# A change to a kernel

A Trainium2 kernel in raw Bass. Each change is traced through the code before it is run; then its result is given, and at the end why.

## The inputs

From the reference program:

~~~python
kernel_name = 'mk_decoder_postln_d1_seqx_r4_be45d5'
~~~

The reference program's inputs, by name, type and shape:

~~~text
x: float32 [16, 256, 256]
ctx_1024: float32 [16, 256, 256]
mask_BxS2_bk0: bool [16, 256]
L0_attn_W_in: float32 [2064, 256]
L0_attn_b_in: float32 [2064]
L0_attn_in_ln_w: float32 [256]
L0_attn_in_ln_b: float32 [256]
L0_attn_W_out: float32 [256, 512]
L0_attn_out_ln_w: float32 [256]
L0_attn_out_ln_b: float32 [256]
L0_attn_smear_factor: float32 [16]
L0_attn_log_scale: float32 [16]
L0_xattn_g1: float32 [256]
L0_xattn_b1: float32 [256]
L0_xattn_g2: float32 [256]
L0_xattn_b2: float32 [256]
L0_xattn_Wq: float32 [256, 1024]
L0_xattn_Wkv: float32 [256, 2048]
L0_xattn_Wout: float32 [1024, 256]
L0_ffn_Wr: float32 [256, 8]
L0_ffn_br: float32 [8]
L0_ffn_W1: float32 [8, 256, 1024]
L0_ffn_b1: float32 [8, 1024]
L0_ffn_W2: float32 [8, 1024, 256]
L0_ffn_b2: float32 [8, 256]
~~~

## The kernel

This version passes the check below. Parts that the changes do not touch are left out, as marked.

~~~python
from contextlib import ExitStack
import numpy as np
import concourse.bass as bass
from concourse import mybir
F32 = mybir.dt.float32
F32R = mybir.dt.float32r
U8 = mybir.dt.uint8
I32 = mybir.dt.int32
U32 = mybir.dt.uint32
ALU = mybir.AluOpType
ACT = mybir.ActivationFunctionType
AX_X = mybir.AxisListType.X
P = 128
B, S, D = 16, 256, 256
TC = S // P
KC = D // P
EPS = 1e-5
HEADS = 16
DH_A = 32
D_EXP = HEADS * DH_A
EC = D_EXP // P
HPC = P // DH_A
# ... lines 23 to 25 left out
INNER = HEADS * DH_X
XC = INNER // P
N_KEYS = 2 * S
NC = N_KEYS // P
PX_RING = 8
X_SCALE = 1.0 / float(np.sqrt(DH_X))
MASKED = -1.0e30
E, F, TOP = 8, 1024, 2
T = B * S
# ... lines 35 to 48 left out
class Signal:
    def __init__(self, sem, per, start=None):
        self.sem, self.per = sem, per
        self.start = per if start is None else start
    def at(self, b, n):
# ... lines 54 to 60 stand in the diff
    with stack:
        def sem(name):
            return stack.enter_context(nc.semaphore(name))
        def sig(name, per, start=None):
            return Signal(sem(name), per, start)
        def keep(name, shape, dt=F32):
            return stack.enter_context(nc.sbuf_tensor(name, shape, dt))
        passed = {e: sem(f"passed_{e}") for e in ("pool", "dve", "sp")}
        ident = keep("ident", [P, P])
        gates = keep("gates", [P, B + 1, TC, TOP])
        counts = keep("counts", [P, E])
        with ExitStack() as inner:
            def half(name, shape):
                return inner.enter_context(nc.sbuf_tensor(name, shape, F32))
            vx = half("x_vx", [P, NC, INNER])
            pt = half("x_pt", [P, PX_RING, N_KEYS])
            wkv_s = vx[:].rearrange("p (k h) n -> p k (h n)", k=KC)
            wq_s = pt[:, 0:KC * INNER // N_KEYS, :].rearrange("p (k h) n -> p k (h n)", k=KC)
            wox = half("wox", [P, XC, D])
            wr_s = half("wr_s", [P, KC, E])
            col = half("col", [P, 28])
# ... lines 82 to 96 stand in the diff
        def bank(name):
            return stack.enter_context(nc.psum_tensor(name, [P, 512], F32))
        win_s = wkv_s
        win_hi = sb("win_hi", [P, KC, 4 * D_EXP], F32R)
        win_lo = sb("win_lo", [P, KC, 4 * D_EXP], F32R)
# ... lines 102 to 106 left out
        onw, onb = row[:, 0:256], row[:, 256:512]
# ... lines 108 to 110 left out
        q_scale = sb("q_scale", [P, EC])
        q_bias = sb("q_bias", [P, EC])
# ... lines 113 to 118 left out
        x_raw = sb("x_raw", [P, TC, D])
        zx = sb("zx", [P, TC, D])
        xn_t = sb("xn_t", [P, KC, S])
        xn_hi = sb("xn_hi", [P, KC, S], F32R)
        xn_lo = sb("xn_lo", [P, KC, S], F32R)
# ... lines 124 to 131 left out
        q_hi = sb("q_hi", [P, EC, S], F32R)
        q_lo = sb("q_lo", [P, EC, S], F32R)
        k_hi = sb("k_hi", [P, EC, S], F32R)
        k_lo = sb("k_lo", [P, EC, S], F32R)
# ... lines 136 to 141 stand in the diff
        prob = sb("prob", [P, PROB_RING, 3 * P])
        low = sb("low", [P, HEADS, TC])
        den = sb("den", [P, HEADS, TC])
        rden = sb("rden", [P, EC, TC])
        rden_wide = sb("rden_wide", [P, TC, EC, DH_A])
        scaled_silu = sb("scaled_silu", [P, S])
# ... lines 148 to 156 stand in the diff
        mv = sb("mv", [P, len(LNS), TC, 2])
        var_eps = sb("var_eps", [P, len(LNS), TC])
        rstd = sb("rstd", [P, len(LNS), TC])
        proj = [bank(f"proj{i}") for i in range(2)]
        score = [bank(f"score{i}") for i in range(2)]
        ptb = [bank(f"ptb{i}") for i in range(2)]
        av = [bank(f"av{i}") for i in range(2)]
# ... lines 164 to 172 stand in the diff
            apart_ = [sig(f"{name}{n}", max(k for k, g in zip(NTH, (0, 1, 1)) if g == n)) for n in range(2)]
# ... lines 174 to 180 stand in the diff
        pos_steps, p_half_ready = sig("pos_steps", 4), sig("p_half_ready", 2)
        q_split, k_split = sig("q_split", 2), sig("k_split", 2)
        out_used = sig("out_used", 1)
        silu_ready = sig("silu_ready", 1, 0)
        score_filled, score_taken = sig("score_filled", HEADS), sig("score_taken", HEADS)
# ... lines 186 to 191 stand in the diff
        N_CONSTS, N_VCONSTS, N_IN, N_LATE = 10, 8 + KC, 16 * (9 + 2 * EC), 16 * 4
        xn_hi_ready, xn_split = sig("xn_hi_ready", 1), sig("xn_split", 1)
        def gate_columns(w, k):
# ... lines 195 to 200 stand in the diff
            def rows_of(nb):
                return x[nb].rearrange("(c p) d -> p c d", p=P)
            def pass_wait(s, value):
                sp.wait_ge(s.sem, value)
                sp.sem_inc(passed["sp"], 1)
            def spread_to(parts, g, sources):
# ... lines 207 to 230 stand in the diff
            w_in_rows = w_in_t.rearrange("(k p) n -> p k n", p=P)
            sp.dma_start(win_s, w_in_rows[:, :, 0:4 * D_EXP]).then_inc(in_weights, 16)
            sp.dma_start(win_y[:], w_in_rows[:, :, 4 * D_EXP:W_COLS]).then_inc(in_weights, 16)
            sp.dma_start(x_again[:], rows_of(0)).then_inc(again_loaded.sem, 16)
            sp.wait_ge(consts, N_CONSTS)
            sp.dma_start(list_dram[0:JUNK, :].rearrange("(p n) a -> p (n a)", p=P), no_token[:].rearrange("p n a -> p (n a)")).then_inc(list_zeroed, 16)
# ... lines 237 to 244 stand in the diff
            sp.dma_start(wr_s[:], wr.rearrange("(k p) n -> p k n", p=P)).then_inc(late_weights, 16)
# ... lines 246 to 259 stand in the diff
            sp.wait_ge(x_loaded.sem, x_loaded.at(B, 16))
            for g in range(HPC):
                sp.wait_ge(parts_loaded[g].sem, parts_loaded[g].at(B - 1, parts_loaded[g].per))
        @block.gpsimd
        def _(pool):
            pool.memset(ident[:], 0.0).then_inc(consts, 1)
# ... lines 266 to 281 left out
            def reciprocal_root(b, ln):
                pool.wait_ge(stats_ready[ln].sem, stats_ready[ln].at(b, NTH[ln]))
                pool.sem_inc(passed["pool"], 1)
                pool.tensor_scalar(var_eps[:, ln, :], mv[:, ln, :, 1], EPS, None, ALU.add).then_inc(var_ready[ln].sem, 1)
                pool.wait_ge(var_ready[ln].sem, var_ready[ln].at(b, NTH[ln]))
                pool.tensor_tensor(rstd[:, ln, :], var_eps[:, ln, :], minus_half[:], ALU.pow).then_inc(rstd_ready[ln].sem, 1)
            def low_q(b):
                for n in range(2):
                    m = slice(2 * n, 2 * n + 2)
                    f = QP + n
                    pool.wait_ge(proj_taken[f % 2].sem, proj_taken[f % 2].at(b, f // 2 + 1))
                    pool.tensor_tensor(q_lo[:, m, :], q_t[:, m, :], q_hi[:, m, :].bitcast(F32), ALU.subtract).then_inc(q_split.sem, 1)
            def low_k(b):
                for n in range(2):
                    m = slice(2 * n, 2 * n + 2)
                    pool.wait_ge(k_hi_ready.sem, k_hi_ready.at(b, n + 1))
# ... lines 298 to 324 stand in the diff
            for hh in range(HPC):
                act.dma_start(smls[DH_A * hh:DH_A * (hh + 1), :],
                              heads_rows[hh:hh + 1, 0:2 * EC].broadcast_to([DH_A, 2 * EC])).then_inc(in_weights, 16)
# ... lines 328 to 338 left out
            def taken(ins, f):
                ins.then_inc(proj_taken[f % 2].sem, 1)
            def filled(b, f):
                act.wait_ge(proj_filled.sem, proj_filled.at(b, f + 1))
            def exps(b, u):
# ... lines 344 to 349 left out
            def take_transposed(b, u):
                act.wait_ge(pt_filled.sem, pt_filled.at(b, u + 1))
                act.wait_ge(av_done.sem, av_done.at(b, u // EC - 1))
                nc.scalar.copy(pt[:, u % PT_RING, :], ptb[u % 2][:, 0:3 * P]).then_inc(pt_taken[u % 2].sem, 1)
            def take_xt(b):
                filled(b, XT)
                for k in range(KC):
                    ins = nc.scalar.activation(xn_t[:, k, :], proj[XT % 2][:, k * S:(k + 1) * S], ACT.Identity,
                                               bias=inb[:, k:k + 1], scale=inw[:, k:k + 1])
                taken(ins, XT)
                act.wait_ge(proj_taken[XT % 2].sem, proj_taken[XT % 2].at(b, XT // 2 + 1))
                nc.scalar.copy(xn_hi[:], xn_t[:]).then_inc(xn_hi_ready.sem, 1)
# ... lines 362 to 380 stand in the diff
                for i in range(2):
                    m = 2 * n + i
                    ins = nc.scalar.activation(k_prev[:, m, 1:S + 1], proj[f % 2][:, i * S:(i + 1) * S], ACT.Identity,
                                               bias=bk[:, m:m + 1], scale=smear[:, m:m + 1])
                ins.then_inc(k_prev_ready.sem, 1)
            def high_k(b, n):
                f = KP + n
                act.wait_ge(proj_taken[f % 2].sem, proj_taken[f % 2].at(b, f // 2 + 1))
                nc.scalar.copy(k_hi[:, 2 * n:2 * n + 2, :], k_t[:, 2 * n:2 * n + 2, :]).then_inc(k_hi_ready.sem, 1)
            def tanh_p(b, n):
                f = PP + n
                act.wait_ge(p_half_ready.sem, p_half_ready.at(b, n + 1))
                act.wait_ge(silu_ready.sem, silu_ready.at(b, 1))
                for i in range(2):
                    m = 2 * n + i
                    ins = nc.scalar.activation(p_tanh[:, m, :], proj[f % 2][:, i * S:(i + 1) * S], ACT.Tanh,
                                               bias=half_bp[:, m:m + 1], scale=0.5)
                taken(ins, f)
            def take_output(c):
                def part(b):
                    filled(b, WO + c)
                    act.wait_ge(out_used.sem, out_used.at(b - 1, 1))
                    taken(nc.scalar.copy(out_s[:, c, :], proj[(WO + c) % 2][:, 0:D]), WO + c)
                return part
            def projections(b):
# ... lines 406 to 432 stand in the diff
        def _(dve):
            def apart(signal, value):
                dve.wait_ge(signal.sem, value)
                dve.sem_inc(passed["dve"], 1)
            def filled(b, f):
                dve.wait_ge(proj_filled.sem, proj_filled.at(b, f + 1))
            def taken(ins, f):
# ... lines 440 to 445 stand in the diff
                ins = dve.tensor_copy(q_parts[3 * DH_A:P, g, :, :],
                                      own_rows[3 * DH_A:P, g, :].unsqueeze(2).broadcast_to([P - 3 * DH_A, EC, S]))
# ... lines 448 to 450 left out
            dve.tensor_scalar(unsmear[:], smear[:], -0.5, 0.5, ALU.mult, ALU.add).then_inc(consts_v, 1)
            dve.tensor_scalar(q_scale[:], q_scale[:], 1.0 / float(np.sqrt(DH_A)), None, ALU.mult).then_inc(consts_v, 1)
# ... lines 453 to 460 left out
            dve.tensor_scalar(smear[:], smear[:], 0.5, 0.5, ALU.mult, ALU.add)
            dve.tensor_tensor(q_bias[:], bq, q_scale[:], ALU.mult)
            dve.tensor_tensor(k_prev[:, :, 0], unsmear[:], bk, ALU.mult).then_inc(consts_v, 1)
            for k in range(KC):
                dve.wait_ge(consts_a, 2 + k + 1)
# ... lines 466 to 480 stand in the diff
                ins.then_inc(half_stats[ln].sem, 1)
                apart(half_stats[ln], half_stats[ln].at(b, NTH[ln]))
                for c in range(TC):
                    ins = dve.bn_aggr(mv[:, ln, c, :], stat[:, ln, c, :])
                ins.then_inc(stats_ready[ln].sem, 1)
            def normalise(ln, out, src, c):
                return dve.tensor_scalar(out, src, mv[:, ln, c, 0:1], rstd[:, ln, c:c + 1], ALU.subtract, ALU.mult)
# ... lines 488 to 506 stand in the diff
                dve.tensor_copy(pos_parts[0:HEADS, :], pos[:]).then_inc(pos_steps.sem, 1)
                dve.wait_ge(pos_steps.sem, pos_steps.at(b, 3))
                dve.tensor_tensor(pos_parts[32:32 + HEADS, :], pos[:], pos_parts[0:HEADS, :].bitcast(F32),
                                  ALU.subtract).then_inc(pos_steps.sem, 1)
            def take_k(b, n):
# ... lines 512 to 521 left out
            def half_p(b, n):
# ... lines 523 to 529 left out
            def gate(b, g):
                if g == 0:
                    filled(b, WO + 1)
                dve.wait_ge(gated.sem, gated.at(b, g))
                dve.wait_ge(av_done.sem, av_done.at(b, g + 1))
# ... lines 535 to 547 stand in the diff
                dve.wait_ge(proj_taken[f % 2].sem, proj_taken[f % 2].at(b - 1, f // 2 + 1))
                dve.scalar_tensor_tensor(out=silu_p, in0=p_tanh[:], scalar=1.0, in1=p_half[:],
                                         op0=ALU.add, op1=ALU.mult).then_inc(silu_ready.sem, 1)
            def masked_scores(b, u):
                apart(pt_filled, pt_filled.at(b, u - PROB_RING + 1))
# ... lines 553 to 558 left out
            def one_over_sums(b, g):
                dve.wait_ge(exp_ready.sem, exp_ready.at(b, EC * (g + 1)))
                dve.reciprocal(rden[:], den[:, EC * g:EC * (g + 1), :]).then_inc(rden_known.sem, 1)
            def widen(b, g):
                dve.wait_ge(rden_known.sem, rden_known.at(b, g + 1))
                dve.wait_ge(av_done.sem, av_done.at(b, g))
                dve.tensor_copy(rden_wide[:], rden[:].rearrange("p m c -> p c m").unsqueeze(3).broadcast_to([P, TC, EC, DH_A])).then_inc(rden_ready.sem, 1)
            def out_stats(b):
# ... lines 567 to 629 stand in the diff
                pe.wait_ge(proj_taken[f % 2].sem, proj_taken[f % 2].at(b, f // 2))
                return proj[f % 2]
            def in_sbuf(b, f):
                pe.wait_ge(proj_taken[f % 2].sem, proj_taken[f % 2].at(b, f // 2 + 1))
# ... lines 634 to 645 left out
            def x_transposed(b):
                bk_ = free(b, XT)
                pe.wait_ge(zx_ready.sem, zx_ready.at(b, 1))
                for k in range(KC):
                    for c in range(TC):
                        ins = transpose(bk_[:, k * S + c * P:k * S + (c + 1) * P], zx[:, c, k * P:(k + 1) * P], ident[:])
                full(ins)
            def project_y(b):
                bk_ = free(b, YP)
                in_sbuf(b, XT)
# ... lines 656 to 662 stand in the diff
                if i == 1:
                    full(ins)
            def chunks_of(f0, col0):
                return [lambda b, m=m: chunk(b, f0 + m // 2, m % 2, col0 + m * P) for m in range(EC)]
# ... lines 667 to 670 left out
            def scores(b, u):
# ... lines 672 to 678 left out
                ins.then_inc(score_filled.sem, 1)
            def transposes(b, u):
                pe.wait_ge(pt_taken[u % 2].sem, pt_taken[u % 2].at(b, u // 2))
                pe.wait_ge(exp_ready.sem, exp_ready.at(b, u + 1))
                for i in range(3):
                    ins = transpose(ptb[u % 2][:, i * P:(i + 1) * P], prob[:, u % PROB_RING, i * P:(i + 1) * P], ident[:])
# ... lines 685 to 692 stand in the diff
                    transpose(av[g % 2][:, S + c * P:S + (c + 1) * P], rden_wide[:, c, :, :].rearrange("p m d -> p (m d)"), ident[:])
                for k in range(2):
                    pe.wait_ge(pt_taken[k].sem, pt_taken[k].at(b, 2 * g + 2))
# ... lines 696 to 702 left out
            def output(c):
                def part(b):
                    pe.wait_ge(gated.sem, gated.at(b - 1, HPC))
                    bk_ = free(b, WO + c)
                    full(project(bk_[:, 0:D], lambda k: gated_t[:, k, c * P:(c + 1) * P], lambda k: wo[:, k, :], EC))
                return part
            for g in range(HPC):
                ins = matmul(av[g // 2][:, (g % 2) * S:(g % 2 + 1) * S], ident[:], causal[:], start=True, stop=True)
            ins.then_inc(av_done.sem, 1)
            for m in range(EC):
# ... lines 713 to 750 stand in the diff
                part(B)
def cross_phase(nc, sem, passed, sig, ctx_in, mask, x1_dram, x2_dram, list_dram, ident, vx, pt, wq_s, wkv_s, wox, wr_s, col, row,
                gates, counts):
    FILLS = 26
# ... lines 755 to 759 left out
    LNS = LN_LAT, LN_CTX, LN_X2 = range(3)
    UNITS = 2 * HEADS
    PROB_RING = 6
    QUADS = HEADS // 4
    with ExitStack() as stack:
        def sb(name, shape, dt=F32):
            return stack.enter_context(nc.sbuf_tensor("x_" + name, shape, dt))
        def bank(name):
            return stack.enter_context(nc.psum_tensor("x_" + name, [P, 512], F32))
        def signal(name, per, start=None):
# ... lines 770 to 772 left out
        before = sb("before", [P, P])
# ... lines 774 to 792 left out
        q_hi = sb("q_hi", [P, XC, S], F32R)
        q_lo = sb("q_lo", [P, XC, S], F32R)
        whole = sb("whole", [P, WHOLES, 2 * S])
        k_hi = sb("k_hi", [P, XC, N_KEYS], F32R)
        k_lo = sb("k_lo", [P, XC, N_KEYS], F32R)
        prob = sb("prob", [P, PROB_RING, N_KEYS])
        low = sb("low", [P, UNITS])
        den = sb("den", [P, UNITS])
# ... lines 801 to 806 left out
        mv = sb("mv", [P, len(LNS), TC, 2])
        var_eps = sb("var_eps", [P, len(LNS), TC])
        rstd = sb("rstd", [P, len(LNS), TC])
# ... lines 810 to 829 left out
        proj = [bank(f"proj{i}") for i in range(2)]
# ... lines 831 to 835 left out
        again_loaded, x2_stored = signal("again_loaded", 16, 0), signal("x2_stored", 16)
        scattered, scatter_over = signal("scattered", 16 * TC * TOP, 0), signal("scatter_over", 1)
        mask_ready = signal("mask_ready", 1)
        residual_ready = signal("residual_ready", 1)
        NTH = (1, 2, 1)
# ... lines 841 to 843 left out
        half_stats, stats_ready, var_ready, rstd_ready = (
            norm_signals(name) for name in ("half_stats", "stats_ready", "var_ready", "rstd_ready"))
        zlat_ready, zctx_ready, x2_ready = signal("zlat_ready", 1), signal("zctx_ready", 1), signal("x2_ready", 1)
        proj_filled = signal("proj_filled", FILLS)
        proj_taken = [signal(f"proj_taken{i}", FILLS // 2) for i in range(2)]
# ... lines 849 to 851 left out
        score_filled, score_taken = signal("score_filled", UNITS), signal("score_taken", UNITS)
        exp_ready, prob_ready = signal("exp_ready", UNITS), signal("prob_ready", HEADS)
        rden_ready = signal("rden_ready", HEADS)
        pt_filled = signal("pt_filled", UNITS)
        pt_taken = [signal(f"pt_taken{i}", HEADS) for i in range(2)]
        av_done = signal("av_done", XC)
# ... lines 858 to 875 left out
            def pass_wait(s, value):
                sp.wait_ge(s.sem, value)
                sp.sem_inc(passed["sp"], 1)
# ... lines 879 to 994 left out
            def taken(ins, f):
                ins.then_inc(proj_taken[f % 2].sem, 1)
            def filled(b, f):
                act.wait_ge(proj_filled.sem, proj_filled.at(b, f + 1))
            def exps(b, u):
                act.wait_ge(score_taken.sem, score_taken.at(b, u + 1))
                slot = prob[:, u % PROB_RING, :]
                nc.scalar.activation(slot, slot, ACT.Exp, bias=low[:, u:u + 1], scale=-1.0,
                                     accum_out=den[:, u:u + 1]).then_inc(exp_ready.sem, 1)
            def take_transposed(b, u):
                act.wait_ge(pt_filled.sem, pt_filled.at(b, u + 1))
                act.wait_ge(av_done.sem, av_done.at(b, u // 4 - 1))
                nc.scalar.copy(pt[:, u % PX_RING, :], ptb[u % 2][:, :]).then_inc(pt_taken[u % 2].sem, 1)
# ... lines 1008 to 1037 left out
            def take_v(b, f, n, half):
                filled(b, f)
                last = (b, XC // 2) if half == 0 else (b - 1, XC)
                act.wait_ge(av_done.sem, av_done.at(*last))
                taken(nc.scalar.copy(vx[:, n, 512 * half:512 * (half + 1)], proj[f % 2][:, :]), f)
            def part(n):
                return lambda b: high_part(b, n)
# ... lines 1045 to 1083 left out
            def filled(b, f):
                dve.wait_ge(proj_filled.sem, proj_filled.at(b, f + 1))
            def taken(ins, f):
                ins.then_inc(proj_taken[f % 2].sem, 1)
# ... lines 1088 to 1107 left out
            def normalise(ln, out, src, c):
                return dve.tensor_scalar(out, src, mv[:, ln, c, 0:1], rstd[:, ln, c:c + 1], ALU.subtract, ALU.mult)
# ... lines 1110 to 1142 left out
            def take_v(b, f, n, half):
                filled(b, f)
                last = (b, XC // 2) if half == 0 else (b - 1, XC)
                dve.wait_ge(av_done.sem, av_done.at(*last))
                taken(dve.tensor_copy(vx[:, n, 512 * half:512 * (half + 1)], proj[f % 2][:, :]), f)
# ... lines 1148 to 1214 left out
            def part(n):
                return lambda b: take_part(b, n)
# ... lines 1217 to 1261 left out
            def in_sbuf(b, f):
                pe.wait_ge(proj_taken[f % 2].sem, proj_taken[f % 2].at(b, f // 2 + 1))
# ... lines 1264 to 1426 left out
        def sb(name, shape, dt=F32):
            return stack.enter_context(nc.sbuf_tensor(name, shape, dt))
        def bank(name):
            return stack.enter_context(nc.psum_tensor(name, [P, 512], F32))
        def sig(name, per, start=None):
            return Signal(sem(name), per, RING * per if start is None else start)
# ... lines 1433 to 1517 left out
            def pass_wait(s, value):
                if not (isinstance(value, int) and value <= 0):
                    sp.wait_ge(s.sem, value)
                    sp.sem_inc(passed["sp"], 1)
# ... lines 1522 to 1877 left out
    smear, scale = a("L0_attn_smear_factor"), a("L0_attn_log_scale")
# ... lines 1879 to 1909 left out
~~~

## The check

Each version is built for the chip and then run in the instruction-level simulator with its race detector on. The run must end, and the outputs must be finite and agree with the reference within bounds. A version can fail by a data race, a semaphore race, a deadlock, NaN or inf, wrong values, a read of memory that it has not written, or a refusal by the build. The simulator fills memory that was never written with NaN and refuses most reads of bytes that still belong to an earlier tile.

## Change 1, to the kernel above

~~~diff
--- before.py
+++ after.py
@@ -54,7 +54,7 @@
         return b * self.per + (self.start + n)
 def decoder_layer(nc, x, ctx_in, mask, w_in_t, w_out_t, wq, wkv, wout, cols, rows, heads_rows, y_bias, wr,
                   w1, b1, w2, b2, out):
-    x1_dram = nc.dram_tensor("x1_rows", (T + S, D), F32).ap()
+    x1_dram = nc.dram_tensor("x1_rows", (T + 2 * S, D), F32).ap()
     x2_dram = nc.dram_tensor("x2_rows", (T + S, D), F32).ap()
     list_dram = nc.dram_tensor("expert_list", (LIST, ENTRY), I32).ap()
     stack = ExitStack()
@@ -82,15 +82,16 @@
             row = half("row", [P, 2 * D + E])
             self_phase(nc, sem, passed, sig, x, w_in_t, w_out_t, wq, wkv, wout, wr, cols, rows, heads_rows, y_bias, x1_dram,
                        list_dram, ident, wq_s, wkv_s, wox, wr_s, col, row, pt[:, KC * INNER // N_KEYS:, :])
-            cross_phase(nc, sem, passed, sig, ctx_in, mask, x1_dram, x2_dram, list_dram, ident, vx, pt, wq_s, wkv_s, wox, wr_s, col,
+            cross_phase(nc, sem, passed, sig, ctx_in, mask, x1_dram[S:T + 2 * S, :], x2_dram, list_dram, ident, vx, pt, wq_s, wkv_s, wox, wr_s, col,
                         row, gates, counts)
         expert_phase(nc, sem, passed, w1, b1, w2, b2, x2_dram, list_dram, out, ident, gates, counts)
 def self_phase(nc, sem, passed, sig, x, w_in_t, w_out_t, wq, wkv, wout, wr, cols, rows, heads_rows, y_bias, x1_dram, list_dram,
                ident, wq_s, wkv_s, wox, wr_s, col, row, spare):
     FILLS = 12
-    XT, YP, QP, WO, KP, PP, VP = 0, 1, 2, 4, 6, 8, 10
+    XT, YP, KP, QP, WO, PP, VP = 0, 1, 2, 4, 6, 8, 10
     LNS = LN_X, LN_OUT, LN_RES = range(3)
-    PROB_RING, PT_RING = 6, 2 * EC
+    PROB_RING, PT_RING = 4, 2 * EC
+    LAG = 3
     with ExitStack() as stack:
         def sb(name, shape, dt=F32):
             return stack.enter_context(nc.sbuf_tensor(name, shape, dt))
@@ -136,6 +137,7 @@
         q_parts = sb("q_parts", [P, HPC, EC, S], F32R)
         k_parts = sb("k_parts", [P, HPC, EC, S], F32R)
         v_a = sb("v_a", [P, TC, D_EXP])
+        v_next = sb("v_next", [P, TC, D_EXP])
         p_tanh = sb("p_tanh", [P, EC, S])
         p_half = sb("p_half", [P, EC, S])
         silu_p, gated_t = (spare[:, 2 * n:2 * n + 2, :].rearrange("p (m h) (i s) -> p (m h i) s", h=2, i=2) for n in range(2))
@@ -148,9 +150,7 @@
         bv_row = sb("bv_row", [P, D_EXP])
         pt = sb("pt", [P, PT_RING, 3 * P])
         x_again = sb("x_again", [P, TC, D])
-        x_res = sb("x_res", [P, TC, D])
         out_s = sb("out_s", [P, TC, D])
-        centred = sb("centred", [P, TC, D])
         res1 = sb("res1", [P, TC, D])
         x1 = sb("x1", [P, TC, D])
         stat = sb("stat", [P, len(LNS), TC, 6])
@@ -164,9 +164,9 @@
         in_weights, late_weights = sem("in_weights"), sem("late_weights")
         consts, consts_v, consts_a = sem("consts"), sem("consts_v"), sem("consts_a")
         list_zeroed, bias_spread = sem("list_zeroed"), sem("bias_spread")
-        x_loaded, again_loaded = sig("x_loaded", 16), sig("again_loaded", 16, 0)
+        x_loaded, again_loaded = sig("x_loaded", 16), sig("again_loaded", 16)
         parts_loaded = [sig(f"parts_loaded{g}", 16 * 8) for g in range(HPC)]
-        x1_stored = sig("x1_stored", 16)
+        x1_stored = sig("x1_stored", 16, 32)
         residual_ready = sig("residual_ready", 1)
         NTH = (1, 1, 2)
         def norm_signals(name):
@@ -174,7 +174,7 @@
             return [apart_[g] for g in (0, 1, 1)]
         half_stats, stats_ready, var_ready, rstd_ready = (
             norm_signals(name) for name in ("half_stats", "stats_ready", "var_ready", "rstd_ready"))
-        zx_ready, x_res_ready, x1_ready = sig("zx_ready", 1), sig("x_res_ready", 1), sig("x1_ready", 1)
+        zx_ready, x_res_ready, x1_ready = sig("zx_ready", 1), sig("x_res_ready", 1), sig("x1_ready", 1, 2)
         proj_filled = sig("proj_filled", FILLS)
         proj_taken = [sig(f"proj_taken{i}", FILLS // 2) for i in range(2)]
         k_prev_ready, k_hi_ready = sig("k_prev_ready", 2), sig("k_hi_ready", 2)
@@ -186,6 +186,7 @@
         exp_ready, rden_ready = sig("exp_ready", HEADS), sig("rden_ready", HPC)
         rden_known = sig("rden_known", HPC)
         gate_scaled = sig("gate_scaled", HPC)
+        v_ready = sig("v_ready", TC)
         pt_filled = sig("pt_filled", HEADS)
         pt_taken = [sig(f"pt_taken{i}", HEADS // 2) for i in range(2)]
         av_done, gated = sig("av_done", HPC), sig("gated", HPC)
@@ -195,6 +196,8 @@
             return w[:, k, 3 * D_EXP:4 * D_EXP].rearrange("p (g m d) -> p g m d", g=HPC, m=EC)
         def gate_columns_of(w, k):
             return w[:, k, 3 * D_EXP:4 * D_EXP].rearrange("p (m g d) -> p g m d", g=HPC, m=EC)
+        def unit(b, n):
+            return (b, n) if n >= 0 else (b - 1, n + HEADS)
         block = stack.enter_context(nc.Block())
         @block.sync
         def _(sp):
@@ -207,24 +210,25 @@
                 for place, src in enumerate(sources):
                     sp.dma_start(parts[DH_A * place:DH_A * (place + 1), g, :, :].bitcast(F32),
                                  src[DH_A * g:DH_A * (g + 1), :, :].bitcast(F32)).then_inc(parts_loaded[g].sem, 16)
-            def spread_q_and_pos(b, g):
+            def spread(b, g):
+                if g == 0:
+                    sp.wait_ge(pos_steps.sem, pos_steps.at(b, 4))
                 sp.wait_ge(score_filled.sem, score_filled.at(b, EC * g + EC))
-                spread_to(q_parts, g, (q_hi, q_lo, q_hi))
                 for n in range(2):
                     sp.dma_start(k_parts[3 * DH_A + n * HEADS:3 * DH_A + (n + 1) * HEADS, g, :, :].bitcast(F32),
                                  pos_parts[32 * n:32 * n + HEADS, :].bitcast(F32).unsqueeze(1).broadcast_to([HEADS, EC, S])).then_inc(parts_loaded[g].sem, 16)
-            def spread_early(b):
-                sp.wait_ge(q_split.sem, q_split.at(b, 2))
-                sp.wait_ge(pos_steps.sem, pos_steps.at(b, 4))
-                for g in range(HPC - 1):
-                    spread_q_and_pos(b, g)
-                sp.wait_ge(k_split.sem, k_split.at(b, 2))
-                for g in range(HPC - 1):
-                    spread_to(k_parts, g, (k_hi, k_hi, k_lo))
-            def spread_last(b):
-                g = HPC - 1
-                spread_q_and_pos(b, g)
+                if g == 0:
+                    sp.wait_ge(k_split.sem, k_split.at(b, 2))
                 spread_to(k_parts, g, (k_hi, k_hi, k_lo))
+                if g == 0:
+                    sp.wait_ge(q_split.sem, q_split.at(b, 2))
+                spread_to(q_parts, g, (q_hi, q_lo, q_hi))
+            def store_x1(b):
+                pass_wait(x1_ready, x1_ready.at(b, 1))
+                sp.dma_start(x1_dram.rearrange("(b c p) d -> b p c d", c=TC, p=P)[b + 1], x1[:]).then_inc(x1_stored.sem, 16)
+            def load_again(b, batch):
+                pass_wait(residual_ready, residual_ready.at(b - 1, 1))
+                sp.dma_start(x_again[:], rows_of(batch)).then_inc(again_loaded.sem, 16)
             sp.dma_start(x_raw[:], rows_of(0)).then_inc(x_loaded.sem, 16)
             sp.dma_start(col[:], cols).then_inc(in_weights, 16)
             sp.dma_start(row[:], rows.broadcast_to([P, rows.shape[1]])).then_inc(in_weights, 16)
@@ -237,8 +241,8 @@
             sp.wait_ge(zx_ready.sem, zx_ready.at(-1, 1))
             sp.dma_start(x_raw[:], rows_of(1)).then_inc(x_loaded.sem, 16)
             sp.wait_ge(consts_v, N_VCONSTS)
-            spread_early(-1)
-            spread_last(-1)
+            for g in range(HPC):
+                spread(-1, g)
             sp.dma_start(wkv_s, wkv.rearrange("(k p) n -> p k n", p=P)).then_inc(late_weights, 16)
             sp.dma_start(wq_s, wq.rearrange("(k p) n -> p k n", p=P)).then_inc(late_weights, 16)
             sp.dma_start(wox[:], wout.rearrange("(m p) n -> p m n", p=P)).then_inc(late_weights, 16)
@@ -246,14 +250,14 @@
             with sp.Fori(0, B) as b:
                 pass_wait(zx_ready, zx_ready.at(b, 1))
                 sp.dma_start(x_raw[:], rows_of((b + 2) % B)).then_inc(x_loaded.sem, 16)
-                pass_wait(x_res_ready, x_res_ready.at(b, 1))
-                sp.dma_start(x_again[:], rows_of(b)).then_inc(again_loaded.sem, 16)
-                spread_early(b)
-                pass_wait(x1_ready, x1_ready.at(b, 1))
-                sp.dma_start(x1_dram.rearrange("(b c p) d -> b p c d", c=TC, p=P)[b], x1[:]).then_inc(x1_stored.sem, 16)
-                spread_last(b)
-            sp.wait_ge(x1_ready.sem, x1_ready.at(B, 1))
-            sp.dma_start(x1_dram.rearrange("(b c p) d -> b p c d", c=TC, p=P)[B], x1[:]).then_inc(x1_stored.sem, 16)
+                for g in range(HPC - 1):
+                    spread(b, g)
+                load_again(b, (b + B - 1) % B)
+                store_x1(b - 1)
+                spread(b, HPC - 1)
+            load_again(B, B - 1)
+            for b in (B - 1, B):
+                store_x1(b)
             sp.wait_ge(x1_stored.sem, x1_stored.at(B, 16))
             sp.wait_ge(list_zeroed, 16)
             sp.wait_ge(late_weights, N_LATE)
@@ -298,27 +302,50 @@
                     pool.tensor_tensor(k_lo[:, m, :], k_t[:, m, :], k_hi[:, m, :].bitcast(F32), ALU.subtract).then_inc(k_split.sem, 1)
             def residual(b):
                 pool.wait_ge(again_loaded.sem, again_loaded.at(b, 16))
-                pool.wait_ge(residual_ready.sem, residual_ready.at(b - 1, 1))
-                pool.tensor_tensor(x_res[:], x_again[:], onb.unsqueeze(1).broadcast_to([P, TC, D]), ALU.add).then_inc(x_res_ready.sem, 1)
-            pool.sem_inc(x_res_ready.sem, 1)
-            for s in (var_ready, rstd_ready):
-                for ln in (LN_OUT, LN_RES):
-                    pool.sem_inc(s[ln].sem, 1)
-            reciprocal_root(-1, LN_X)
+                pool.tensor_tensor(x_again[:], x_again[:], onb.unsqueeze(1).broadcast_to([P, TC, D]), ALU.add).then_inc(x_res_ready.sem, 1)
+            def low_x(b):
+                pool.wait_ge(xn_hi_ready.sem, xn_hi_ready.at(b, 1))
+                pool.tensor_tensor(xn_lo[:], xn_t[:], xn_hi[:].bitcast(F32), ALU.subtract).then_inc(xn_split.sem, 1)
+            def values_in_place(b):
+                pool.wait_ge(av_done.sem, av_done.at(b - 1, HPC))
+                for f in (VP, VP + 1):
+                    pool.wait_ge(proj_taken[f % 2].sem, proj_taken[f % 2].at(b - 1, f // 2 + 1))
+                    pool.sem_inc(passed["pool"], 1)
+                    pool.tensor_copy(v_a[:, f - VP, :], v_next[:, f - VP, :]).then_inc(v_ready.sem, 1)
+            def normalise(ln, out, src, ready, b):
+                pool.wait_ge(rstd_ready[ln].sem, rstd_ready[ln].at(b, NTH[ln]))
+                pool.sem_inc(passed["pool"], 1)
+                for c in range(TC):
+                    ins = pool.tensor_scalar(out[:, c, :], src[:, c, :], mv[:, ln, c, 0:1], rstd[:, ln, c:c + 1], ALU.subtract, ALU.mult)
+                ins.then_inc(ready.sem, 1)
+            def x_normalised(b):
+                reciprocal_root(b, LN_X)
+                normalise(LN_X, zx, x_raw, zx_ready, b)
+            def x1_of(b):
+                reciprocal_root(b, LN_RES)
+                pool.wait_ge(x1_stored.sem, x1_stored.at(b, 0))
+                normalise(LN_RES, x1, res1, x1_ready, b)
+            pool.sem_inc(x1_ready.sem, 1)
+            pool.sem_inc(v_ready.sem, TC)
+            x_normalised(-1)
             pool.wait_ge(in_weights, N_IN)
+            low_x(-1)
+            low_k(-1)
             low_q(-1)
-            low_k(-1)
-            reciprocal_root(0, LN_X)
+            x_normalised(0)
             with pool.Fori(0, B) as b:
+                low_x(b)
+                reciprocal_root(b - 1, LN_OUT)
+                values_in_place(b)
+                residual(b - 1)
+                low_k(b)
+                low_q(b)
+                x_normalised(b + 1)
+                x1_of(b - 1)
+            for b in (B - 1, B):
+                reciprocal_root(b, LN_OUT)
                 residual(b)
-                low_q(b)
-                for ln in (LN_OUT, LN_RES):
-                    reciprocal_root(b, ln)
-                low_k(b)
-                reciprocal_root(b + 1, LN_X)
-            residual(B)
-            for ln in (LN_OUT, LN_RES):
-                reciprocal_root(B, ln)
+                x1_of(b)
         @block.scalar
         def _(act):
             act.dma_start(by[:], y_bias).then_inc(in_weights, 16)
@@ -362,19 +389,19 @@
             def take_y(b):
                 filled(b, YP)
                 taken(nc.scalar.activation(gate_tanh[:], proj[YP % 2][0:HEADS, 0:S], ACT.Tanh, bias=half_by[:, 0:1], scale=0.5), YP)
-            def take_q(b, n):
+            def take_q(b, n, i):
                 f = QP + n
-                if n == 0:
+                if n == 0 and i == 0:
                     act.wait_ge(q_split.sem, q_split.at(b - 1, 2))
                     for g in range(HPC):
                         act.wait_ge(parts_loaded[g].sem, parts_loaded[g].at(b - 1, parts_loaded[g].per))
                 filled(b, f)
+                m = 2 * n + i
                 for dst in (q_t, q_hi):
-                    for i in range(2):
-                        m = 2 * n + i
-                        ins = nc.scalar.activation(dst[:, m, :], proj[f % 2][:, i * S:(i + 1) * S], ACT.Identity,
-                                                   bias=q_bias[:, m:m + 1], scale=q_scale[:, m:m + 1])
-                taken(ins, f)
+                    ins = nc.scalar.activation(dst[:, m, :], proj[f % 2][:, i * S:(i + 1) * S], ACT.Identity,
+                                               bias=q_bias[:, m:m + 1], scale=q_scale[:, m:m + 1])
+                if i == 1:
+                    taken(ins, f)
             def smear_k(b, n):
                 f = KP + n
                 filled(b, f)
@@ -406,27 +433,30 @@
                 take_xt(b)
                 take_y(b)
                 for n in range(2):
-                    take_q(b, n)
-                for n in range(2):
                     smear_k(b, n)
                     high_k(b, n)
                 for n in range(2):
+                    for i in range(2):
+                        take_q(b, n, i)
+                for n in range(2):
                     tanh_p(b, n)
-            for s in (exp_ready, *pt_taken):
-                act.sem_inc(s.sem, s.per)
+            act.sem_inc(exp_ready.sem, HEADS)
+            for s in pt_taken:
+                act.sem_inc(s.sem, (HEADS - LAG) // 2)
+            act.sem_inc(pt_taken[0].sem, 1)
             projections(-1)
-            steps = {1: [take_xt], 2: [take_y], 3: [lambda b: take_q(b, 0)], 4: [lambda b: take_q(b, 1)],
-                     5: [take_output(0)], 6: [take_output(1)], 7: [lambda b: smear_k(b, 0)], 9: [lambda b: smear_k(b, 1), lambda b: high_k(b, 0)],
-                     11: [lambda b: high_k(b, 1)], 12: [lambda b: tanh_p(b, 0)],
+            steps = {1: [take_xt], 3: [take_y], 4: [lambda b: smear_k(b, 0)], 5: [lambda b: smear_k(b, 1)], 6: [lambda b: high_k(b, 0)],
+                     7: [lambda b: high_k(b, 1), lambda b: take_q(b, 0, 0)], 8: [lambda b: take_q(b, 0, 1)], 9: [lambda b: take_q(b, 1, 0)],
+                     10: [lambda b: take_q(b, 1, 1), take_output(0)], 11: [take_output(1)], 13: [lambda b: tanh_p(b, 0)],
                      14: [lambda b: tanh_p(b, 1)]}
             with act.Fori(0, B) as b:
-                for i in range(HEADS + 3):
-                    if i < HEADS:
-                        exps(b, i)
-                    if i >= 3:
-                        take_transposed(b, i - 3)
+                for i in range(HEADS):
+                    exps(b, i)
+                    take_transposed(*unit(b, i - LAG))
                     for part in steps.get(i, ()):
                         part(b)
+            for i in range(LAG):
+                take_transposed(*unit(B, i - LAG))
             for c in range(TC):
                 take_output(c)(B)
         @block.vector
@@ -440,6 +470,9 @@
                 ins.then_inc(proj_taken[f % 2].sem, 1)
             dve.memset(silu_p, 0.0)
             dve.memset(gated_t, 0.0)
+            for part in (prob, pt, v_a, out_s):
+                dve.memset(part[:], 0.0)
+            dve.memset(den[:], 1.0)
             dve.memset(one_keep[:], 1.0).then_inc(consts_v, 1)
             dve.wait_ge(consts, N_CONSTS)
             for g in range(HPC):
@@ -466,15 +499,12 @@
                 dve.tensor_tensor(win_lo[:, k, 0:3 * D_EXP], win_s[:, k, 0:3 * D_EXP], win_hi[:, k, 0:3 * D_EXP].bitcast(F32), ALU.subtract)
                 dve.tensor_tensor(gate_columns(win_lo, k), gate_columns_of(win_s, k), gate_columns(win_hi, k).bitcast(F32),
                                   ALU.subtract).then_inc(consts_v, 1)
-            for s in (half_stats, stats_ready):
-                for ln in (LN_OUT, LN_RES):
-                    dve.sem_inc(s[ln].sem, 1)
-            for s in (residual_ready, x1_ready, x1_stored, out_used, score_taken):
+            for s in (residual_ready, x1_stored, score_taken):
                 dve.sem_inc(s.sem, s.per)
             for s in (rden_known, rden_ready):
-                dve.sem_inc(s.sem, HPC)
+                dve.sem_inc(s.sem, HPC - 1)
             for s in (gate_scaled, gated):
-                dve.sem_inc(s.sem, HPC - 1)
+                dve.sem_inc(s.sem, HPC - 2)
             def stats(b, ln, sources):
                 for c in range(TC):
                     ins = dve.bn_stats(stat[:, ln, c, :], sources[c])
@@ -488,19 +518,12 @@
             def x_stats(b):
                 dve.wait_ge(x_loaded.sem, x_loaded.at(b, 16))
                 stats(b, LN_X, [x_raw[:, c, :] for c in range(TC)])
-            def x_normalised(b):
-                dve.wait_ge(rstd_ready[LN_X].sem, rstd_ready[LN_X].at(b, NTH[LN_X]))
-                for c in range(TC):
-                    ins = normalise(LN_X, zx[:, c, :], x_raw[:, c, :], c)
-                ins.then_inc(zx_ready.sem, 1)
-            def low_x(b):
-                dve.wait_ge(xn_hi_ready.sem, xn_hi_ready.at(b, 1))
-                dve.tensor_tensor(xn_lo[:], xn_t[:], xn_hi[:].bitcast(F32), ALU.subtract).then_inc(xn_split.sem, 1)
             def forget_gates(b):
                 dve.wait_ge(proj_taken[YP % 2].sem, proj_taken[YP % 2].at(b, YP // 2 + 1))
                 dve.tensor_scalar(gate_sig[:], gate_tanh[:], 0.5, 0.5, ALU.mult, ALU.add).then_inc(pos_steps.sem, 1)
                 dve.wait_ge(pos_steps.sem, pos_steps.at(b, 1))
                 dve.tensor_tensor_scan(pos[:], one_keep[:], gate_sig[:], 0.0, ALU.mult, ALU.add).then_inc(pos_steps.sem, 1)
+            def place_pos(b):
                 dve.wait_ge(pos_steps.sem, pos_steps.at(b, 2))
                 for g in range(HPC):
                     dve.wait_ge(parts_loaded[g].sem, parts_loaded[g].at(b - 1, parts_loaded[g].per))
@@ -535,13 +558,11 @@
                 dve.tensor_tensor(scaled_silu[:], av[g % 2][:, S:2 * S], silu_p[:, g, :], ALU.mult).then_inc(gate_scaled.sem, 1)
                 dve.wait_ge(gate_scaled.sem, gate_scaled.at(b, g + 1))
                 dve.tensor_tensor(gated_t[:, g, :], av[g % 2][:, 0:S], scaled_silu[:], ALU.mult).then_inc(gated.sem, 1)
-            def last_gate(b):
-                gate(b - 1, HPC - 1)
-            def take_v(b):
-                dve.wait_ge(av_done.sem, av_done.at(b - 1, HPC))
-                for f in (VP, VP + 1):
-                    filled(b - 1, f)
-                    taken(dve.tensor_tensor(v_a[:, f - VP, :], proj[f % 2][:, :], bv_row[:], ALU.add), f)
+            def take_v(b, c):
+                f = VP + c
+                filled(b, f)
+                dve.wait_ge(v_ready.sem, v_ready.at(b, c + 1))
+                taken(dve.tensor_tensor(v_next[:, c, :], proj[f % 2][:, :], bv_row[:], ALU.add), f)
             def silu(b):
                 dve.wait_ge(gated.sem, gated.at(b - 1, HPC))
                 f = PP + 1
@@ -567,63 +588,67 @@
                 f = WO + 1
                 dve.wait_ge(proj_taken[f % 2].sem, proj_taken[f % 2].at(b, f // 2 + 1))
                 stats(b, LN_OUT, [out_s[:, c, :] for c in range(TC)])
-            def residual_sum(b):
+            def centred(b):
+                dve.wait_ge(x1_ready.sem, x1_ready.at(b - 1, 1))
                 dve.wait_ge(rstd_ready[LN_OUT].sem, rstd_ready[LN_OUT].at(b, NTH[LN_OUT]))
                 for c in range(TC):
-                    ins = dve.scalar_tensor_tensor(out=centred[:, c, :], in0=out_s[:, c, :],
+                    ins = dve.scalar_tensor_tensor(out=res1[:, c, :], in0=out_s[:, c, :],
                                                    scalar=mv[:, LN_OUT, c, 0:1], in1=onw,
                                                    op0=ALU.subtract, op1=ALU.mult)
                 ins.then_inc(out_used.sem, 1)
+            def residual_sum(b):
                 dve.wait_ge(x_res_ready.sem, x_res_ready.at(b, 1))
                 dve.wait_ge(out_used.sem, out_used.at(b, 1))
                 for c in range(TC):
-                    ins = dve.scalar_tensor_tensor(out=res1[:, c, :], in0=centred[:, c, :], scalar=rstd[:, LN_OUT, c:c + 1],
-                                                   in1=x_res[:, c, :], op0=ALU.mult, op1=ALU.add)
+                    ins = dve.scalar_tensor_tensor(out=res1[:, c, :], in0=res1[:, c, :], scalar=rstd[:, LN_OUT, c:c + 1],
+                                                   in1=x_again[:, c, :], op0=ALU.mult, op1=ALU.add)
                 ins.then_inc(residual_ready.sem, 1)
             def residual_stats(b):
                 dve.wait_ge(residual_ready.sem, residual_ready.at(b, 1))
                 stats(b, LN_RES, [res1[:, c, :] for c in range(TC)])
-            def x1_of(b):
-                dve.wait_ge(x1_stored.sem, x1_stored.at(b, 0))
-                dve.wait_ge(rstd_ready[LN_RES].sem, rstd_ready[LN_RES].at(b, NTH[LN_RES]))
-                for c in range(TC):
-                    ins = normalise(LN_RES, x1[:, c, :], res1[:, c, :], c)
-                ins.then_inc(x1_ready.sem, 1)
             dve.wait_ge(bias_spread, EC)
             dve.tensor_copy(bv_row[:], proj[0][:, :]).then_inc(consts_v, 1)
             x_stats(-1)
-            x_normalised(-1)
-            low_x(-1)
             forget_gates(-1)
+            place_pos(-1)
             for n in range(2):
                 take_k(-1, n)
             for n in range(2):
                 half_p(-1, n)
             x_stats(0)
-            x_normalised(0)
-            steps = {0: [take_v], 1: [last_gate], 2: [low_x, silu], 3: [forget_gates], 7: [out_stats], 8: [residual_sum, lambda b: take_k(b, 0)], 9: [residual_stats, lambda b: gate(b, 0)],
-                     10: [lambda b: take_k(b, 1)], 11: [lambda b: half_p(b, 0)], 12: [x1_of], 13: [lambda b: half_p(b, 1), lambda b: gate(b, 1)],
-                     14: [lambda b: x_stats(b + 1)], 16: [lambda b: x_normalised(b + 1)], 17: [lambda b: gate(b, 2)]}
+            steps = {0: [lambda b: one_over_sums(b - 1, 3), lambda b: take_v(b - 1, 0)],
+                     1: [lambda b: widen(b - 1, 3), lambda b: gate(b - 1, 2)],
+                     2: [lambda b: take_v(b - 1, 1)],
+                     3: [lambda b: out_stats(b - 1)],
+                     4: [lambda b: one_over_sums(b, 0), forget_gates],
+                     5: [lambda b: widen(b, 0), lambda b: gate(b - 1, 3)],
+                     6: [lambda b: take_k(b, 0), lambda b: centred(b - 1)],
+                     7: [lambda b: take_k(b, 1)],
+                     8: [lambda b: one_over_sums(b, 1), silu],
+                     9: [lambda b: widen(b, 1), place_pos],
+                     10: [lambda b: x_stats(b + 1)],
+                     11: [lambda b: residual_sum(b - 1)],
+                     12: [lambda b: one_over_sums(b, 2), lambda b: residual_stats(b - 1)],
+                     13: [lambda b: widen(b, 2), lambda b: half_p(b, 0)],
+                     14: [lambda b: half_p(b, 1), lambda b: gate(b, 0)],
+                     15: [lambda b: gate(b, 1)]}
             with dve.Fori(0, B) as b:
-                for i in range(HEADS + 2):
-                    if i < HEADS:
-                        masked_scores(b, i)
-                    if i >= EC and i % EC == 0:
-                        one_over_sums(b, i // EC - 1)
-                    if i >= EC and i % EC == 1:
-                        widen(b, i // EC - 1)
-                    for part in steps.get(i, ()):
+                for i in range(HEADS):
+                    masked_scores(b, i)
+                    for part in steps[i]:
                         part(b)
-            take_v(B)
-            last_gate(B)
-            for part in (out_stats, residual_sum, residual_stats, x1_of):
-                part(B)
+            for i in (0, 1, 2, 5):
+                for part in (steps[i] if i != 5 else steps[i][1:]):
+                    part(B)
+            for b in (B - 1, B):
+                for part in (out_stats, centred, residual_sum, residual_stats):
+                    part(b)
         @block.tensor
         def _(pe):
             pe.wait_ge(consts, N_CONSTS)
             pe.wait_ge(in_weights, N_IN)
-            for s, n in ((score_filled, HEADS), (pt_filled, HEADS),
-                         (av_done, HPC - 1)):
+            for s, n in ((score_filled, HEADS), (pt_filled, HEADS - LAG),
+                         (av_done, HPC - 2)):
                 pe.sem_inc(s.sem, n)
             matmul, transpose = nc.tensor.matmul, nc.tensor.transpose
             def free(b, f):
@@ -656,7 +681,7 @@
                 full(project(bk_[0:HEADS, 0:S], lambda k: win_y[:, k, :], lambda k: xn_t[:, k, :], KC))
             def chunk(b, f, i, col0):
                 bk_ = free(b, f) if i == 0 else proj[f % 2]
-                if f == QP and i == 0:
+                if f == KP and i == 0:
                     pe.wait_ge(xn_split.sem, xn_split.at(b, 1))
                 ins = project_parts(bk_[:, i * S:(i + 1) * S], lambda a, k: win_parts[a][:, k, col0:col0 + P],
                                     lambda a, k: xn_parts[a][:, k, :])
@@ -685,8 +710,7 @@
                 ins.then_inc(pt_filled.sem, 1)
             def values(b, g):
                 if g == 0:
-                    in_sbuf(b - 1, VP)
-                    in_sbuf(b - 1, VP + 1)
+                    pe.wait_ge(v_ready.sem, v_ready.at(b, TC))
                 pe.wait_ge(gated.sem, gated.at(b, g - 1))
                 pe.wait_ge(rden_ready.sem, rden_ready.at(b, g + 1))
                 for c in range(TC):
@@ -713,38 +737,44 @@
                 transpose(proj[0][:, m * P:(m + 1) * P], bv[:, m:m + 1].broadcast_to([P, P]), ident[:]).then_inc(bias_spread, 1)
             pe.wait_ge(consts_v, N_VCONSTS)
             outputs = [output(c) for c in range(TC)]
-            inputs = [x_transposed, project_y, *chunks_of(QP, 0), *chunks_of(KP, D_EXP), *chunks_of(PP, 3 * D_EXP),
+            inputs = [x_transposed, project_y, *chunks_of(KP, D_EXP), *chunks_of(QP, 0), *chunks_of(PP, 3 * D_EXP),
                       lambda b: project_v(b, 0), lambda b: project_v(b, 1)]
             def skip(b, f):
                 free(b, f)
                 in_sbuf(b, f - 1) if f > 0 else in_sbuf(b - 1, FILLS - 1)
                 pe.sem_inc(proj_taken[f % 2].sem, 1)
                 pe.sem_inc(proj_filled.sem, 1)
-            n_first = 2 + EC
+            n_first = 2 + 2 * EC
             for part in inputs[:n_first]:
                 part(-1)
             for c in range(TC):
                 skip(-1, WO + c)
             for part in inputs[n_first:]:
                 part(-1)
-            before_ = {2: inputs[1], 3: inputs[3], 4: inputs[5]}
-            before_.update({6 + n: part for n, part in enumerate(inputs[n_first:])})
-            after_ = {0: inputs[0], 2: inputs[2], 3: inputs[4], 4: outputs[0], 5: outputs[1]}
+            k_chunks, q_chunks, p_chunks = (inputs[2 + n * EC:2 + (n + 1) * EC] for n in range(3))
+            v_parts = inputs[2 + 3 * EC:]
+            before_ = {3: k_chunks[0], 4: k_chunks[1], 5: k_chunks[3], 6: q_chunks[1], 7: q_chunks[3], 10: outputs[1], 12: p_chunks[1],
+                       13: p_chunks[3]}
+            after_ = {0: inputs[0], 2: inputs[1], 4: k_chunks[2], 5: q_chunks[0], 6: q_chunks[2], 8: outputs[0], 11: p_chunks[0],
+                      12: p_chunks[2], 14: v_parts[0], 15: v_parts[1]}
+            def group_over(b, i):
+                g = (i - EC - LAG) // EC
+                if (i - EC - LAG) % EC == 0:
+                    values(*((b, g) if g >= 0 else (b - 1, g + HPC)))
             scores(0, 0)
             with pe.Fori(0, B) as b:
-                for i in range(HEADS + 4):
+                for i in range(HEADS):
                     if i in before_:
                         before_[i](b)
-                    if 3 <= i < HEADS + 3:
-                        transposes(b, i - 3)
-                    if i + 1 < HEADS:
-                        scores(b, i + 1)
-                    elif i == HEADS + 2:
-                        scores(b + 1, 0)
-                    if i >= EC + 3 and (i - EC - 3) % EC == 0:
-                        values(b, (i - EC - 3) // EC)
+                    transposes(*unit(b, i - LAG))
+                    scores(*((b, i + 1) if i + 1 < HEADS else (b + 1, 0)))
+                    group_over(b, i)
                     if i in after_:
                         after_[i](b)
+            for i in range(LAG + 1):
+                if i < LAG:
+                    transposes(*unit(B, i - LAG))
+                group_over(B, i)
             for f in range(WO):
                 skip(B, f)
             for part in outputs:
~~~

### Trace

1. Hunks in order.
- `x1_dram` grows to T+2S rows; `cross_phase` gets `x1_dram[S:T+2*S]`.
- Fill order becomes XT 0, YP 1, KP 2-3, QP 4-5, WO 6-7, PP 8-9, VP 10-11; `PROB_RING` 6→4; `LAG = 3`.
- `v_next` is added; `x_res` and `centred` go.
- `again_loaded` start becomes 16, `x1_stored` start 32, `x1_ready` start 2; `v_ready` is new; `unit(b, n)` is new.
- SP: `spread`, `store_x1`, `load_again`.
- Pool: takes `low_x`, `values_in_place`, `normalise`, `x1_of`; `residual` now works in place.
- ACT: `take_q` is split by chunk, with new credits, step table and loop.
- DVE: memsets, credits, `take_v` into `v_next`, `centred` into `res1`, new step table.
- PE: credits, prologue, `before_`/`after_`, `group_over`, and a loop of 16 trips with a tail.

2. Space and indices. Per partition `v_next` adds 2*512*4 = 4096 B; `x_res` and `centred` free 2*2048 = 4096 B; `prob` frees 2*384*4 = 3072 B. The net shrinks. Stores go to block b+1 for b = -1..16, blocks 0..17, and (4096+512)/256 = 18 blocks exist. The slice from S gives the cross phase the same block numbers as before. Closed.

3. Store counts. `x1_stored.at(b, 0)` = 16b+32. The DVE seeds 16, so `x1_of(-1)` waits 16 and `x1_of(0)` waits 32, met by `store_x1(-1)`. The end wait is 16*16+48 = 304 = 16 + 18*16. `x1_ready` is seeded 1, `centred(-1)` waits 1, and `store_x1(-1)` waits 2, met by `x1_of(-1)`. Closed.

4. Carry-over of the attention tail. `pt_filled` is seeded 13; trips 0, 1, 2 run u = 13, 14, 15 of b = -1 and reach 16. `pt_taken` is seeded 7 and 6; copies of u = 13, 14, 15 give 8 and 8. `values(-1, 3)` at i = 3 waits 8 and 8. `av_done` is 2+1 = 3, then 4. `gated` goes 2, 3 at DVE step 1, 4 at step 5. `rden_known` goes from 3 to 4 at step 0. All agree.

5. Does `residual_ready` fit its new use? `at(-1, 1)` = 1, and `for s in (residual_ready, x1_stored, score_taken)` seeds 1. But `residual_sum(-1)` now runs in trip 0 and brings it to 2. So `load_again(0, ...)` waits for 1, which the seed meets, and may overwrite `x_again` while `residual_sum(-1)` reads it. In trip b the wait is b+1, which is the value before `residual_sum(b-1)`. SP before that waits `score_filled` and `q_split`. `low_q` needs ACT's step 10, which proves `masked_scores(b, 10)`, yet the sum stands at DVE step 11. Nothing orders the two: a possible data race on `x_again`, if SP ever gets there.

6. The proj banks in trip 0, one wait at a time. `free(b, f)` waits `proj_taken[f % 2].at(b, f // 2)`.
- XT (0) after i = 0 needs VP's take, DVE step 0.
- YP (1) after i = 2 needs VP+1's take, DVE step 2.
- KP (2) before i = 3 needs `take_xt`, ACT step 1.
- KP+1 (3) after i = 4 needs `take_y`, ACT step 3.
- QP (4) after i = 5 needs the take of fill 2. The lines of `take_k` are left out, but `high_k` waits for this take and neither `smear_k` nor `high_k` makes it. It stands at DVE step 6; `masked_scores(b, 6)` needs scores 6 and transposes 2, both issued earlier in PE trip 5.
- QP+1 (5) after i = 6 needs DVE step 7, whose scores 7 are issued in PE trip 6.
- WO (6) after i = 8 needs `take_q(b, 0, 1)`, ACT step 8. That follows `take_transposed(b, 5)`, fed by PE trip 8's transposes, which precede `after_[8]`.
These all progress.

7. WO+1 (7) stands in `before_`: `10: outputs[1]`. `free(0, 7)` waits `proj_taken[1].at(0, 3)` = 6+3 = 9. Bank 1 has 6 from b = -1, 7 after `take_y`, 8 after fill 3. The ninth is `taken(ins, f)` in `take_q(b, 1, 1)`, under `if i == 1`. The table puts it at ACT step 10: `10: [lambda b: take_q(b, 1, 1), take_output(0)]`. Can ACT reach it while PE waits?

8. In ACT trip 10 the order is `exps(b, 10)`, `take_transposed(*unit(b, 7))`, then the parts. `exps` needs `masked_scores(b, 10)`, whose scores PE issued in trip 9; its `apart` wait needs `pt_filled.at(0, 7)` = 23. `take_transposed(0, 7)` waits `pt_filled.at(0, 8)` = 24. The count by hand is 13 seeded, +3 in trips 0-2, and +7 (u = 0..6) in trips 3-9, which is 23. The 24th comes from `transposes(*unit(b, 7))` in PE trip 10.

9. PE trip 10 executes `if i in before_: before_[i](b)` first and `transposes(*unit(b, i - LAG))` second. So PE waits for 9 on `proj_taken[1]`, held behind ACT's wait for 24 on `pt_filled`, and that increment stands behind PE's wait. Could another increment help? Fill 5 has no other taker: `skip` runs only in the prologue and tail. `pt_filled` is incremented only in `transposes` once the seed is in. Each engine's stream blocks at its wait. The cycle closes on every schedule.

10. Do the other `before_` entries share this? 4, 5, 6, 7, 12 and 13 are `k_chunks[1]`, `k_chunks[3]`, `q_chunks[1]`, `q_chunks[3]`, `p_chunks[1]`, `p_chunks[3]`, all with i = 1, so they use `proj[f % 2]` without `free`. Entry 3 needs ACT step 1 only. Only entry 10 deadlocks.

11. Is the race of step 5 met first? `load_again(0)` comes after `spread(0, 0)`, which waits `q_split.at(0, 2)`. The second `low_q` half waits for `proj_taken[1]` at `at(0, 3)`, the same missing 9. SP therefore never reaches the load, and the race lies behind the deadlock.

12. Anything earlier? `v_next` is written by DVE `take_v(-1, 0)` and read by Pool after the `proj_taken` wait. The `v_a` memset precedes those takes on the DVE. `res1` is written by `centred` after `x1_ready`. `out_s`, `prob`, `pt` and `den` are filled by memset before first reads. Pool touches no PSUM in its new work. `xn_lo` is rewritten only after XT(b) was filled, behind PE's older matmuls, which complete in order as the Trainium skill's TensorE page states. No earlier fault appears.

13. Forecast: the first fault should be the cycle in trip 0 at i = 10: PE in `outputs[1]` for fill 5's take, ACT in `take_transposed(0, 7)` for PE's transposes. It is certain on every schedule; the `residual_ready` surplus would be a race only once that is past.

Verdict before the run: it deadlocks (chance of passing: 3 in 100).

### Result

The version failed with a data race.

~~~text
RaceCondition: Single-core race (core 0)
WRITE(k_hi) without proper synchronization with prior op READ(k_hi) that updates parts_loaded2 to 64, but this WRITE only waited on parts_loaded2 >= 0. The prior op is SDMA packets on HWDGE queue of SP (qSPDynamicHW) engines 0,1,2,3,4,5,6,7,8,9,10,11,12,13,14,15 (#27 on engine 0).
Prior Instruction I-88 :  SP DMACopy out=[dt.float32@k_parts_set+133120:[[4096, 32], [1, 1024]]] in=[dt.float32@k_hi_set+65536:[[1024, 32], [1, 1024]]] queue=qSPDynamicHW mode=Copy oob_is_err=True cce_op=AluOpType.bypass single_packet=False ant_dge_precooked=False  update:S[parts_loaded2]+=16
Current Instruction I-570 : ACT TensorCopy wait:S[proj_taken0]>=R[Activation_tmp_567] out=[dt.float32r@k_hi_set:[[1024, 128], [1, 512]]] in=[dt.float32@k_t_set:[[1024, 128], [1, 512]]]  update:S[k_hi_ready]++1
~~~

## Trying a fix

The message says that `high_k(0, 0)` on ACT rewrites `k_hi` while the prologue's `spread(-1, 2)` may still read it: 64 counts its two position copies and two K copies, and ACT's only wait on `parts_loaded2` was for 0, from `take_q(-1, 0, 0)`. Formerly QP preceded KP, so `take_q`'s wait covered `k_hi` too. The new fill order and step table put `high_k` at steps 6 and 7, ahead of `take_q`. The full-count wait belongs before the first K copy; ACT order then carries it to `q_hi`.

Two faults lie behind it. Steps 7 to 9 show the `outputs[1]` cycle: that fill must follow `transposes`. Step 5's `residual_ready` seed also lets `residual_stats(-1)` pass before its own sum; without the seed both waits count `residual_sum`.

~~~diff
--- before.py
+++ after.py
@@ -394,6 +394,4 @@
                 if n == 0 and i == 0:
                     act.wait_ge(q_split.sem, q_split.at(b - 1, 2))
-                    for g in range(HPC):
-                        act.wait_ge(parts_loaded[g].sem, parts_loaded[g].at(b - 1, parts_loaded[g].per))
                 filled(b, f)
                 m = 2 * n + i
@@ -414,4 +412,7 @@
                 f = KP + n
                 act.wait_ge(proj_taken[f % 2].sem, proj_taken[f % 2].at(b, f // 2 + 1))
+                if n == 0:
+                    for g in range(HPC):
+                        act.wait_ge(parts_loaded[g].sem, parts_loaded[g].at(b - 1, parts_loaded[g].per))
                 nc.scalar.copy(k_hi[:, 2 * n:2 * n + 2, :], k_t[:, 2 * n:2 * n + 2, :]).then_inc(k_hi_ready.sem, 1)
             def tanh_p(b, n):
@@ -500,5 +501,5 @@
                 dve.tensor_tensor(gate_columns(win_lo, k), gate_columns_of(win_s, k), gate_columns(win_hi, k).bitcast(F32),
                                   ALU.subtract).then_inc(consts_v, 1)
-            for s in (residual_ready, x1_stored, score_taken):
+            for s in (x1_stored, score_taken):
                 dve.sem_inc(s.sem, s.per)
             for s in (rden_known, rden_ready):
@@ -754,7 +755,7 @@
             k_chunks, q_chunks, p_chunks = (inputs[2 + n * EC:2 + (n + 1) * EC] for n in range(3))
             v_parts = inputs[2 + 3 * EC:]
-            before_ = {3: k_chunks[0], 4: k_chunks[1], 5: k_chunks[3], 6: q_chunks[1], 7: q_chunks[3], 10: outputs[1], 12: p_chunks[1],
+            before_ = {3: k_chunks[0], 4: k_chunks[1], 5: k_chunks[3], 6: q_chunks[1], 7: q_chunks[3], 12: p_chunks[1],
                        13: p_chunks[3]}
-            after_ = {0: inputs[0], 2: inputs[1], 4: k_chunks[2], 5: q_chunks[0], 6: q_chunks[2], 8: outputs[0], 11: p_chunks[0],
+            after_ = {0: inputs[0], 2: inputs[1], 4: k_chunks[2], 5: q_chunks[0], 6: q_chunks[2], 8: outputs[0], 10: outputs[1], 11: p_chunks[0],
                       12: p_chunks[2], 14: v_parts[0], 15: v_parts[1]}
             def group_over(b, i):
~~~

ACT waits for all of `spread(b - 1, g)` before it touches `k_hi`; those copies need nothing from trip b, so no cycle forms. In PE trip 10 the transposes now precede `outputs[1]`, so ACT reaches the missing take. Without the seed, `load_again(b)` waits for `residual_sum(b - 1)`, DVE step 11, whose input was loaded a trip earlier; the tail's count of 17 also fits. The left-out waits of `take_k`, `half_p` and `scores` remain the main risk. Chance of passing: 77 in 100.

The patched version passed the check.

The run confirms that the simulator finds no race or deadlock and correct values with all three repairs together, though the patched version was not run on a chip. The patch cures the `k_hi` fault: the wait is moved, not doubled, and the new fill order stays. It gives up only the place of `outputs[1]` ahead of trip 10's transposes. The `residual_ready` and `outputs[1]` hunks were not tested alone.

## Why change 1 failed

The full completion count shows that a DMA has finished, and a smaller count does not, as the Trainium skill's DMA page states. `k_hi` is a source of SP's `spread_to(k_parts, g, (k_hi, k_hi, k_lo))`, so its next write needs those copies finished for every `g`. Before the change, `take_q(b, 0)` at step 3 held the wait and `high_k` followed at 9 and 11.

A chip could be harmed: an unfinished copy made by `spread(-1, g)` could pick up the keys written by `high_k(0, 0)`, which belong to the next batch (`rows_of(1)` instead of `rows_of(0)`).

The trace in hindsight. Step 12 failed. It asked "Anything earlier?", checked `v_next`, `res1` and the memset buffers, and concluded "No earlier fault appears", without listing who reads `k_hi`. Step 6 walked ACT's table past `high_k` but tested only bank counts. `6: [lambda b: high_k(b, 0)]` beside `7: [..., lambda b: take_q(b, 0, 0)]`, with the loop inside `take_q`, showed it.

Step 13 therefore ranked the faults wrongly: the write is at ACT step 6, before the trip 10 cycle. In step 10, "Entry 3 needs ACT step 1 only" is also not exact: `k_chunks[0]` waits for `xn_split` from Pool's `low_x` as well, though entry 3 still closes no cycle.

The cycle of steps 7 to 9 recounts correctly; no run reached it, and the patched version lacks it because `outputs[1]` now stands in `after_`, behind the transposes. The seed of step 5 also recounts correctly as too weak a wait in `load_again`; the trace omitted that it weakens the wait of `residual_stats` as well. No run showed either race, and the patched version has no such seed.

To carry over. When two stages on one engine are swapped, list every buffer that the stage moved forward reads or writes, and check that each wait on which those accesses relied, for a DMA or for another engine, does not stand only in the stage now behind it.
